# A change to a kernel

A Trainium2 kernel in raw Bass. Each change is traced through the code before it is run; then its result is given, and at the end why.

## The inputs

From the reference program:

~~~python
kernel_name = 'mk_adaln_attn_ffn_d1_seqx_r8_e28fe4'
~~~

The reference program's inputs, by name, type and shape:

~~~text
x: float32 [8, 128, 512]
itok_B_3_7: int32 [8]
itok_B_0_23: int32 [8]
L0_cond_weight: float32 [8, 512, 512]
L0_attn_wq: float32 [512, 512]
L0_attn_wk: float32 [128, 512]
L0_attn_wv: float32 [128, 512]
L0_attn_wo: float32 [512, 512]
L0_cond2_W: float32 [512, 512]
L0_cond2_b: float32 [512]
L0_cond2_lora_As: float32 [32, 512, 16]
L0_cond2_lora_Bs: float32 [32, 16, 512]
L0_ffn_gate_q: int32 [1376, 512]
L0_ffn_gate_scale: float32 [1376]
L0_ffn_gate_A: float32 [512, 32]
L0_ffn_gate_B: float32 [32, 1376]
L0_ffn_up_q: int32 [1376, 512]
L0_ffn_up_scale: float32 [1376]
L0_ffn_up_A: float32 [512, 32]
L0_ffn_up_B: float32 [32, 1376]
L0_ffn_down_q: int32 [512, 1376]
L0_ffn_down_scale: float32 [512]
L0_ffn_down_A: float32 [1376, 32]
L0_ffn_down_B: float32 [32, 512]
~~~

## The kernel

This version passes the check below. Parts that the changes do not touch are left out, as marked.

~~~python
from contextlib import ExitStack
import concourse.bass as bass
from concourse import mybir
ALU = mybir.AluOpType
ACT = mybir.ActivationFunctionType
AX_X = mybir.AxisListType.X
F32 = mybir.dt.float32
F32R = mybir.dt.float32r
BF16 = mybir.dt.bfloat16
I32 = mybir.dt.int32
P = 128
H = 512
KB = H // P
B, S = 8, 128
HALVES = 2
NB = B // HALVES
T = NB * S
NH, NKV, HD = 32, 8, 16
GROUPS = NH // NKV
PAIRS = NKV // 2
QK_SCALE = HD ** -0.5
ADAPTERS, SLOTS, R2 = 8, 32, 16
R = 32
I_TILES = 11
IP = I_TILES * P
PROJ = 6
Q_ZERO, Q_STEP, LR_SCALE, LORA_SCALE = 7.5, 0.005, 0.02, 2.0
D_CHUNKS = (I_TILES + 1) // 2
W_CHUNKS = I_TILES + D_CHUNKS
U_CHUNKS = W_CHUNKS - I_TILES % 2
PROJ_BANK = (4, 5, 6, 7, 0, 2)
ROT = 1 + GROUPS
S_BANK = (4, 5, 3)
ST_BANK = (6, 7)
LATE = D_CHUNKS - 3
ORDER = [x for s in range(8 * NB) for x in [("scores", s)] + ([("max", s // 8 - 1)] if s > 8 and s % 8 == 1 else [])]
ORDER.append(("max", NB - 1))
LEAD = 14
ON = NB - 1 + GROUPS
ST_ORDER = [0, 2, 4, 6, 1, 3, 5, 7]
MASKED = -1e30
REC = 0
KSEL_AT = (2, 4)
EVACUATE_AT = 3
NORMALISE_AT = 1
SPLIT_AT = 2
SHIFT_AT = 6
RECIPROCALS_AT = (28, 29, 30, 31)
VALUES_AT = (0, 2)
WARM = (8, 12, 12, 3, 2, 10)
def adaln_attn_ffn(nc, xT, ids, cond_w, proj_w, wo_w, c2_w, c2_b, c2_A, c2_B, gu_q, dn_q, scales,
                   gA, uA, gB, uB, dA, dB, rope_tab, causal, eye, key_rows, head_cols, out):
    with ExitStack() as ctx:
        def sb(name, shape, dt):
            return ctx.enter_context(nc.sbuf_tensor(name, shape, dt))
        def sem(name):
            return ctx.enter_context(nc.semaphore(name))
        bank = [ctx.enter_context(nc.psum_tensor(f"bank{k}", [P, T], F32)) for k in range(8)]
        projw = sb("projw", [P, 2, KB, PROJ * P], F32R)
        wow = sb("wow", [P, 2, KB, H], F32R)
        guA = sb("guA", [P, 2, KB, 4, R], F32R)
        guB = sb("guB", [P, 2, IP], F32R)
        dnA = sb("dnA", [P, I_TILES, 4, R], F32R)
        dnB = sb("dnB", [P, H], F32R)
        headsel = sb("headsel", [NH, NKV, P], F32R)
        rope = sb("rope", [P, 2, S], F32)
        maskq = sb("maskq", [P, NB * S], BF16)
        eyef = sb("eyef", [P, P], F32)
        eyeb = sb("eyeb", [P, P], BF16)
        keyrow = sb("keyrow", [P, 4], F32)
        headcol = sb("headcol", [NH, GROUPS], F32)
        headrow = sb("headrow", [NH, NKV], F32)
        ones2 = sb("ones2", [P, 2, 32], F32)
        scale = sb("scale", [P, 2 * I_TILES + KB], F32)
        bias2 = sb("bias2", [P, KB], F32)
        ids_sb = sb("ids_sb", [1, 2 * B], I32)
        xres = sb("xres", [P, KB, T], F32)
        with nc.sbuf_tensor("qlm0", [P, GROUPS, T], F32R) as qlm0:
            pass
        stage = sb("stage", [P, 4, 1024], F32)
        wf = sb("wf", [P, 2, 1024], F32R)
        vpad = sb("vpad", [P, NB, NKV, 32], F32)
        slots = sb("slots", [P, 8, T], F32)
        nrm = sb("nrm", [P, 2, T], F32)
        pv = sb("pv", [P, T], F32)
        khi = sb("khi", [P, 2, T], F32R)
        mx = sb("mx", [P, 2, NKV, GROUPS], F32)
        loraA = sb("loraA", [P, NB, KB, R2], F32)
        loraB = sb("loraB", [P, H], F32)
        lorah = sb("lorah", [P, T], F32)
        xc = sb("xc", [P, 2, KB, T], F32R)
        with nc.sbuf_tensor("rawp", [P, KB, PROJ * P], F32) as raw_proj:
            pass
        arena = sb("arena", [P, 3 * 4096], F32R)
        att = xc
        qhh = arena[:, 0:4096].rearrange("p (t j n) -> p t j n", t=2, j=GROUPS)
        x1 = arena[:, 0:4096].rearrange("p (a k n) -> p a k n", a=2, k=KB)
        khl = arena[:, 4096:8192].rearrange("p (g n) -> p g n", g=NKV)
        ksel = arena[:, 8192:12288].rearrange("p (g n) -> p g n", g=NKV)
        xb = arena[:, 4096:8192].rearrange("p (a k n) -> p a k n", a=2, k=KB)
        w2 = arena[:, 8192:12288].rearrange("p (a k n) -> p a k n", a=2, k=KB)
        z = arena[:, 11264:12288].rearrange("p (w n) -> p w n", w=2)
        xcf = xc[:, :, :, :].rearrange("p a k n -> p (a k n)")
        stage_flat = stage[:, :, :].rearrange("p a n -> p (a n)")
        slots_flat = slots[:, :, :].rearrange("p a n -> p (a n)")
        adapter = [stage_flat[:, 0:2048], stage_flat[:, 2048:4096], slots_flat[:, 2048:4096], slots_flat[:, 0:2048]]
        raw_w2 = stage_flat[:, 0:2048].rearrange("p (k n) -> p k n", k=KB)
        raw_wo = stage_flat[:, 2048:4096].rearrange("p (k n) -> p k n", k=KB)
        raw_B = stage_flat[:, 2048:2048 + IP]
        raw_dB = stage_flat[:, 2048 + IP:2048 + IP + H]
        raw_dA = stage_flat[:, 2048 + IP:2048 + IP + I_TILES * R].rearrange("p (n r) -> p n r", r=R)
        raw_guA = stage_flat[:, 2048:3072].rearrange("p (w k c r) -> p w k c r", w=2, k=KB, c=4)
        U_SLOT = (2, 3, 6, 7)
        R_SLOT = (2, 4, 5, 6, 7)
        kdup = (slots[:, 3, :], nrm[:, 1, :])
        qlm = (qlm0[:, :, :], wf[:, :, :].rearrange("p a n -> p (a n)").rearrange("p (j n) -> p j n", j=GROUPS))
        def hid(n, part):
            if n < 4:
                return xcf[:, 1024 * n + 512 * part:1024 * n + 512 * part + 512]
            at = (1024 * (n - 4) if n < 8 else 8192 + 1024 * (n - 8)) + 512 * part
            return arena[:, at:at + 512]
        def f(ap):
            return ap.bitcast(F32)
        def wi(m):
            return (m + 2) % 4
        wi_uses = [len([m for m in range(W_CHUNKS) if wi(m) == s]) for s in range(4)]
        def wait_convert(eng, i, m):
            s = wi(m)
            eng.wait_ge(s_wi[s], 16 * (i * wi_uses[s] + m // 4 + 1))
            if 2 <= m < I_TILES + 2:
                eng.wait_ge(s_gu, i * I_TILES + m - 1)
            elif m >= I_TILES + 2:
                eng.wait_ge(s_dn, i * D_CHUNKS + m - I_TILES - 1)
        s_wi = [sem(f"s_wi{n}") for n in range(4)]
        s_gu = sem("s_gu")
        s_dn = sem("s_dn")
        s_wc = [sem(f"s_wc{n}") for n in range(NB)]
        s_x = [sem(f"s_xin{n}") for n in range(NB)]
        s_ids = sem("s_ids")
        s_rawp = [sem(f"s_rawp{n}") for n in range(KB)]
        s_condb = sem("s_condb")
        s_w2raw = sem("s_w2raw")
        s_raw = [sem(f"s_raw{n}") for n in range(4)]
        s_c2 = sem("s_c2")
        s_zeros = sem("s_zeros")
        s_la = sem("s_la")
        s_lb = sem("s_lb")
        s_reshi = sem("s_reshi")
        s_reslo = sem("s_reslo")
        s_wolo = sem("s_wolo")
        s_w2lo = sem("s_w2lo")
        s_w2hi = sem("s_w2hi")
        s_wf = sem("s_wf")
        s_wfu = sem("s_wfu")
        s_hlo = sem("s_hlo")
        s_t = sem("s_t")
        s_y = sem("s_y")
        s_out = [sem(f"s_out{n}") for n in range(HALVES)]
        s_const = sem("s_const")
        s_projhi = sem("s_projhi")
        s_cond = sem("s_cond")
        s_xchi = sem("s_xchi")
        s_rope = sem("s_rope")
        s_kdup = [sem(f"s_kdup{n}") for n in range(2)]
        s_km = sem("s_km")
        s_sel = sem("s_sel")
        s_ksel = [sem(f"s_ksel{n}") for n in range(2)]
        s_ksin = sem("s_ksin")
        s_krope = sem("s_krope")
        s_projlo = sem("s_projlo")
        s_qhi = sem("s_qhi")
        s_proj = sem("s_proj")
        s_vT = sem("s_vT")
        s_on = sem("s_on")
        s_onlast = sem("s_onlast")
        s_ahi = sem("s_ahi")
        s_ST = sem("s_ST")
        s_pused = sem("s_pused")
        s_exp = sem("s_exp")
        s_x1 = sem("s_x1")
        s_x1hi = sem("s_x1hi")
        s_xbhi = sem("s_xbhi")
        s_g = sem("s_g")
        s_th = sem("s_th")
        s_h = sem("s_h")
        s_hhi = sem("s_hhi")
        s_h1 = sem("s_h1")
        s_tgu = sem("s_tgu")
        s_sw = sem("s_sw")
        s_sin = sem("s_sin")
        s_cos = sem("s_cos")
        s_alo = sem("s_alo")
        s_p = sem("s_p")
        s_x1lo = sem("s_x1lo")
        s_init = sem("s_init")
        s_headrow = sem("s_headrow")
        s_xclo = sem("s_xclo")
        s_khi = sem("s_khi")
        s_klo = sem("s_klo")
        s_qlo = sem("s_qlo")
        s_S = sem("s_S")
        s_max = sem("s_max")
        s_mT = sem("s_mT")
        s_shift = sem("s_shift")
        s_shift2 = sem("s_shift2")
        s_pv = sem("s_pv")
        s_rec = sem("s_rec")
        s_vtr = sem("s_vtr")
        s_v = sem("s_v")
        s_wo = sem("s_wo")
        s_lh = sem("s_lh")
        s_lhs = sem("s_lhs")
        s_xblo = sem("s_xblo")
        s_zp = sem("s_zp")
        s_zhi = sem("s_zhi")
        s_z = sem("s_z")
        s_u = sem("s_u")
        s_dl = sem("s_dl")
        s_dno = sem("s_dno")
        block = ctx.enter_context(nc.Block())
        @block.sync
        def _(sp):
            def load_adapter(i, b):
                a = sp.value_load(ids_sb[0:1, i * NB + b:i * NB + b + 1], min_val=0, max_val=ADAPTERS - 1)
                sp.dma_start(adapter[b], cond_w[bass.ds(a, 1)].rearrange("a p n -> p (a n)")).then_inc(s_wc[b], 16)
            def load_x(i):
                for b in range(NB):
                    sp.dma_start(xres[:, :, S * b:S * b + S], xT[i, :, :, S * b:S * b + S]).then_inc(s_x[b], 16)
            load_x(0)
            sp.dma_start(ids_sb[:, :], ids).then_inc(s_ids, 16)
            sp.wait_ge(s_ids, 16)
            for i in range(HALVES):
                if i == 0:
                    for b in range(NB):
                        load_adapter(0, b)
                    for k in range(KB):
                        sp.dma_start(raw_proj[:, k, :], proj_w[:, PROJ * P * k:PROJ * P * (k + 1)]).then_inc(s_rawp[k], 16)
                if i == 0:
                    sp.wait_ge(s_condb, 2)
                    sp.dma_start(stage_flat[:, 2048:4096], wo_w).then_inc(s_raw[0], 16)
                sp.wait_ge(s_krope, i + 1)
                for t in range(2):
                    for r in range(2):
                        sp.dma_start(kdup[t][64 * r:64 * r + 64, :],
                                     slots[64 * t:64 * t + 64, 2, :]).then_inc(s_kdup[t], 16)
                if i:
                    sp.wait_ge(s_c2, i * KB)
                sp.wait_ge(s_zeros, 4)
                for b in range(NB):
                    a = sp.value_load(ids_sb[0:1, B + i * NB + b:B + i * NB + b + 1], min_val=0, max_val=SLOTS - 1)
                    sp.dma_start(loraA[:, b, :, :].rearrange("p k r -> p (k r)"),
                                 c2_A[bass.ds(a, 1)].rearrange("a p n -> p (a n)")).then_inc(s_la, 16)
                    sp.dma_start(loraB[32 * b:32 * b + R2, :],
                                 c2_B[bass.ds(a, 1)].rearrange("a r n -> r (a n)")).then_inc(s_lb, 16)
                def load_w2():
                    sp.wait_ge(s_ST, (i + 1) * 8 * NB)
                    sp.dma_start(stage_flat[:, 0:2048], c2_w).then_inc(s_w2raw, 16)
                if i:
                    load_w2()
                else:
                    for r, parts in enumerate([[(0, gB), (IP, dB)], [(0, uB), (IP, dA)], [(0, gA), (512, uA)]]):
                        sp.wait_ge(s_reshi, (1, 3, 7)[r])
                        if r:
                            sp.wait_ge(s_reslo, 2 * r)
                        else:
                            sp.wait_ge(s_wolo, 1)
                        for at, src in parts:
                            sp.dma_start(stage_flat[:, 2048 + at:2048 + at + src.shape[1]],
                                         src).then_inc(s_raw[r + 1], 16)
                        if r == 0:
                            load_w2()
                    sp.wait_ge(s_reshi, 8)
                    sp.wait_ge(s_reslo, 5)
                for m in range(W_CHUNKS):
                    s = wi(m)
                    if m < 2:
                        sp.wait_ge(s_condb, i * (NB - 1) + 2)
                    elif m < 4:
                        sp.wait_ge(s_w2lo, i * KB + KB)
                        sp.wait_ge(s_w2hi, i * KB + KB)
                    else:
                        sp.wait_ge(s_wf, i * W_CHUNKS + m - 3)
                        sp.wait_ge(s_wfu, i * U_CHUNKS + m - 3)
                    n = 512 if m == W_CHUNKS - 1 and I_TILES % 2 else 1024
                    src = gu_q[m] if m < I_TILES else dn_q[m - I_TILES, :, 0:n]
                    sp.dma_start(stage[:, s, 0:n].bitcast(I32), src).then_inc(s_wi[s], 16)
                if i + 1 < HALVES:
                    sp.wait_ge(s_wf, (i + 1) * W_CHUNKS)
                    sp.wait_ge(s_wfu, (i + 1) * U_CHUNKS)
                    load_adapter(i + 1, 0)
                    load_adapter(i + 1, 1)
                    sp.wait_ge(s_hlo, (i + 1) * I_TILES)
                    sp.wait_ge(s_t, (i + 1) * KB)
                    load_x(i + 1)
                    load_adapter(i + 1, 2)
                for k in range(KB):
                    sp.wait_ge(s_y, i * KB + k + 1)
                    sp.dma_start(out[i, :, k], slots[:, k, :]).then_inc(s_out[i], 16)
                if i + 1 < HALVES:
                    sp.wait_ge(s_out[i], KB * 16)
                    load_adapter(i + 1, 3)
            for i in range(HALVES):
                sp.wait_ge(s_out[i], KB * 16)
        @block.scalar
        def _(act):
            for dst, src in ((rope[:, :, :], rope_tab), (maskq[:, :], causal), (eyef[:, :], eye),
                             (keyrow[:, :], key_rows), (headcol[:, :], head_cols), (scale[:, :], scales),
                             (bias2[:, :], c2_b)):
                act.dma_start(dst, src).then_inc(s_const, 16)
            def project_hi(k):
                act.wait_ge(s_rawp[k], 16)
                nc.scalar.activation(projw[:, 0, k, :], raw_proj[:, k, :], ACT.Copy).then_inc(s_projhi, 1)
            def resident_hi(r):
                act.wait_ge(s_raw[r], 16 if r == 0 else 32)
                if r == 0:
                    nc.scalar.activation(wow[:, 0, :, :], raw_wo, ACT.Copy).then_inc(s_reshi, 1)
                elif r == 1:
                    nc.scalar.activation(guB[:, 0, :], raw_B, ACT.Copy).then_inc(s_reshi, 1)
                    nc.scalar.activation(dnB[:, :], raw_dB, ACT.Copy).then_inc(s_reshi, 1)
                elif r == 2:
                    nc.scalar.activation(guB[:, 1, :], raw_B, ACT.Copy).then_inc(s_reshi, 1)
                    for c in (0, 1, 3):
                        nc.scalar.activation(dnA[:, :, c, :], raw_dA, ACT.Copy).then_inc(s_reshi, 1)
                else:
                    nc.scalar.activation(guA[:, :, :, :, :], raw_guA, ACT.Copy).then_inc(s_reshi, 1)
            for i in range(HALVES):
                if i == 0:
                    project_hi(0)
                for k in range(KB):
                    act.wait_ge(s_cond, i * KB + k + 1)
                    nc.scalar.activation(xc[:, 0, k, :], bank[k][:, :], ACT.Copy).then_inc(s_xchi, 1)
                if i == 0:
                    for k in range(1, KB):
                        project_hi(k)
                    resident_hi(0)
                    act.wait_ge(s_const, 16 * 7)
                def k_hi(t):
                    act.wait_ge(s_kdup[t], 32 * (i + 1))
                    nc.scalar.activation(khi[64:128, t, :], kdup[t][64:128, :], ACT.Copy).then_inc(s_khi, 1)
                def k_masked(t):
                    act.wait_ge(s_klo, i * 2 + t + 1)
                    for g in range(4):
                        nc.scalar.activation(khl[:, 4 * t + g, :], kdup[t], ACT.Copy,
                                             scale=keyrow[:, g:g + 1]).then_inc(s_km, 1)
                def q_hi(j):
                    act.wait_ge(s_rope, i * GROUPS + j + 1)
                    if i == 0 and j == 0:
                        act.wait_ge(s_projlo, KB)
                    for t in range(2):
                        for r in (t, 1 - t):
                            nc.scalar.activation(qhh[64 * r:64 * r + 64, t, j, :], slots[64 * t:64 * t + 64, 4 + j, :],
                                                 ACT.Copy).then_inc(s_qhi, 1)
                k_hi(0)
                k_hi(1)
                k_masked(0)
                q_hi(0)
                k_masked(1)
                act.wait_ge(s_proj, i * PROJ + PROJ)
                nc.scalar.activation(nrm[:, 0, :], bank[PROJ_BANK[-1]][:, :], ACT.Copy).then_inc(s_vT, 1)
                for j in range(1, GROUPS):
                    q_hi(j)
                def copy_shift(b):
                    act.wait_ge(s_shift, i * NB + b + 1)
                    nc.scalar.activation(qlm[1][64:64 + NH, :, S * b:S * b + S],
                                         f(qlm[0][64:64 + NH, :, S * b:S * b + S]), ACT.Copy).then_inc(s_shift2, 1)
                def evacuate(b):
                    act.wait_ge(s_pused, i * 8 + 2 * b + 2)
                    if b:
                        act.wait_ge(s_on, i * (NB - 1) + b)
                    nc.scalar.activation(pv[:, :], bank[0][:, :], ACT.Copy).then_inc(s_pv, 1)
                def attention_hi(b):
                    act.wait_ge(s_on, i * (NB - 1) + b + 1)
                    nc.scalar.activation(att[:, 0, :, S * b:S * b + S],
                                         nrm[:, b % 2, :].rearrange("p (j n) -> p j n", j=GROUPS),
                                         ACT.Copy).then_inc(s_ahi, 1)
# ... lines 376 to 400 left out
                for k in range(KB):
                    act.wait_ge(s_x1, i * KB + k + 1)
                    nc.scalar.activation(x1[:, 0, k, :], xres[:, k, :], ACT.Copy).then_inc(s_x1hi, 1)
                if i == 0:
                    resident_hi(2)
                    resident_hi(3)
                def convert(m):
                    if m == W_CHUNKS - 1 and I_TILES % 2:
                        return
                    wait_convert(act, i, m)
                    nc.scalar.activation(wf[:, m % 2, 512:1024], stage[:, wi(m), 512:1024].bitcast(I32), ACT.Copy,
                                         bias=-Q_ZERO).then_inc(s_wfu, 1)
# ... lines 413 to 418 left out
                def tanh(n):
                    act.wait_ge(s_g, i * I_TILES + n + 1)
                    nc.scalar.activation(slots[:, 4 + n % 2, :], slots[:, n % 2, :], ACT.Tanh,
                                         scale=0.5).then_inc(s_th, 1)
                def hidden_hi(n):
                    act.wait_ge(s_h, i * I_TILES + n + 1)
                    nc.scalar.activation(hid(n, 0), slots[:, U_SLOT[n % 4], :], ACT.Copy).then_inc(s_hhi, 1)
                for n in range(I_TILES):
                    gate, up = bank[4 * (n % 2)], bank[4 * (n % 2) + 1]
                    convert(n + 2)
                    act.wait_ge(s_gu, i * I_TILES + n + 1)
                    if n >= 2:
                        act.wait_ge(s_h1, i * I_TILES + n - 1)
                    nc.scalar.activation(slots[:, n % 2, :], gate[:, :], ACT.Copy,
                                         scale=scale[:, n:n + 1]).then_inc(s_tgu, 1)
                    if n >= 4:
                        act.wait_ge(s_hlo, i * I_TILES + n - 3)
                    nc.scalar.activation(slots[:, U_SLOT[n % 4], :], up[:, :], ACT.Copy,
                                         scale=scale[:, I_TILES + n:I_TILES + n + 1]).then_inc(s_tgu, 1)
# ... lines 438 to 447 left out
        def _(pool):
# ... lines 449 to 457 left out
            nc.gpsimd.tensor_tensor(wow[:, 1, :, :], raw_wo, f(wow[:, 0, :, :]), ALU.subtract).then_inc(s_wolo, 1)
            for i in range(HALVES):
                def rotate(t):
                    x, sw = slots[:, R_SLOT[t], :], slots[:, t % 2, :]
                    pool.wait_ge(s_sw, i * ROT + t + 1)
                    sw3 = sw.rearrange("p (b n) -> p b n", b=NB)
                    sin = rope[:, 1:2, :].broadcast_to([P, NB, S])
                    nc.gpsimd.tensor_tensor(sw3, sw3, sin, ALU.mult).then_inc(s_sin, 1)
                    pool.wait_ge(s_sin, i * GROUPS + t)
                    pool.wait_ge(s_cos, i * ROT + t + 1)
                    nc.gpsimd.tensor_tensor(x, x, sw, ALU.add).then_inc(s_rope, 1)
# ... lines 469 to 480 left out
                def normalise(b):
                    pool.wait_ge(s_pv, i * (NB - 1) + b + 1)
                    pool.wait_ge(s_rec, i * 16 + 4 * b + 4)
                    nc.gpsimd.tensor_tensor(nrm[:, b % 2, :], pv[:, :], nrm[:, b % 2, :], ALU.mult).then_inc(s_on, 1)
                def attention_lo(b):
                    pool.wait_ge(s_ahi, i * ON + b + 1)
                    nc.gpsimd.tensor_tensor(att[:, 1, :, S * b:S * b + S],
                                            nrm[:, b % 2, :].rearrange("p (j n) -> p j n", j=GROUPS),
                                            f(att[:, 0, :, S * b:S * b + S]), ALU.subtract).then_inc(s_alo, 1)
# ... lines 490 to 511 left out
                for k in range(KB):
                    pool.wait_ge(s_x1hi, i * KB + k + 1)
                    nc.gpsimd.tensor_tensor(x1[:, 1, k, :], xres[:, k, :], f(x1[:, 0, k, :]),
                                            ALU.subtract).then_inc(s_x1lo, 1)
                for n in range(I_TILES):
                    pool.wait_ge(s_hhi, i * I_TILES + n + 1)
                    nc.gpsimd.tensor_tensor(hid(n, 1), slots[:, U_SLOT[n % 4], :], f(hid(n, 0)),
                                            ALU.subtract).then_inc(s_hlo, 1)
        @block.vector
        def _(dve):
# ... lines 522 to 529 left out
            def resident_lo(r):
                sub = nc.vector.tensor_tensor
                dve.wait_ge(s_reshi, (1, 3, 7, 8)[r])
                if r == 3:
                    sub(guA[:, :, :, 2, :], raw_guA[:, :, :, 2, :], f(guA[:, :, :, 0, :]),
                        ALU.subtract).then_inc(s_reslo, 1)
                    return
                sub(guB[96:128, r - 1, :], raw_B[96:128], f(guB[96:128, r - 1, :]), ALU.subtract).then_inc(s_reslo, 1)
                if r == 1:
                    sub(dnB[96:128, :], raw_dB[96:128], f(dnB[96:128, :]), ALU.subtract).then_inc(s_reslo, 1)
                else:
                    sub(dnA[:, :, 2, :], raw_dA, f(dnA[:, :, 0, :]), ALU.subtract).then_inc(s_reslo, 1)
            def project_lo(k):
                dve.wait_ge(s_projhi, k + 1)
                nc.vector.tensor_tensor(projw[:, 1, k, :], raw_proj[:, k, :], f(projw[:, 0, k, :]),
                                        ALU.subtract).then_inc(s_projlo, 1)
            for i in range(HALVES):
                if i == 0:
                    project_lo(0)
                for k in range(KB):
                    dve.wait_ge(s_xchi, i * KB + k + 1)
                    nc.vector.tensor_tensor(xc[:, 1, k, :], bank[k][:, :], f(xc[:, 0, k, :]),
                                            ALU.subtract).then_inc(s_xclo, 1)
                if i == 0:
                    for k in range(1, KB):
                        project_lo(k)
                def rotate(t):
                    ps = bank[PROJ_BANK[t]]
                    dve.wait_ge(s_proj, i * PROJ + t + 1)
                    if t == 2:
                        dve.wait_ge(s_krope, i + 1)
                    if t >= 3:
                        dve.wait_ge(s_rope, i * GROUPS + t - 2)
                    nc.vector.stream_shuffle(slots[:, t % 2, :], ps[:, :],
                                             [16 * (p // 16) + (p + 8) % 16 for p in range(32)]).then_inc(s_sw, 1)
                    cos = rope[:, 0:1, :].broadcast_to([P, NB, S])
                    nc.vector.tensor_tensor(slots[:, R_SLOT[t], :].rearrange("p (b n) -> p b n", b=NB),
                                            ps[:, :].rearrange("p (b n) -> p b n", b=NB), cos,
                                            ALU.mult).then_inc(s_cos, 1)
                def rotate_k():
                    x, sw = slots[:, R_SLOT[0], :], slots[:, 0, :]
                    sw3 = sw.rearrange("p (b n) -> p b n", b=NB)
                    dve.wait_ge(s_sw, i * ROT + 1)
                    nc.vector.tensor_tensor(sw3, sw3, rope[:, 1:2, :].broadcast_to([P, NB, S]),
                                            ALU.mult).then_inc(s_ksin, 1)
                    dve.wait_ge(s_ksin, i + 1)
                    dve.wait_ge(s_cos, i * ROT + 1)
                    nc.vector.tensor_tensor(x, x, sw, ALU.add).then_inc(s_krope, 1)
                def k_lo(t):
                    dve.wait_ge(s_khi, i * 2 + t + 1)
                    nc.vector.tensor_tensor(kdup[t][64:128, :], kdup[t][64:128, :], f(khi[64:128, t, :]),
                                            ALU.subtract).then_inc(s_klo, 1)
                def q_lo(j):
                    dve.wait_ge(s_qhi, i * 16 + 4 * j + 3)
                    for t in range(2):
                        nc.vector.tensor_tensor(qlm[t][0:64, j, :], slots[64 * t:64 * t + 64, 4 + j, :],
                                                f(qhh[64 * t:64 * t + 64, t, j, :]), ALU.subtract).then_inc(s_qlo, 1)
                def maxima(s):
                    b, j, t = s // 8, s % 8 // 2, s % 2
                    at = S_BANK[ORDER.index(("scores", s)) % 3]
                    dve.wait_ge(s_S, i * 32 + s + 1)
                    nc.vector.tensor_reduce(mx[:, b % 2, 4 * t:4 * t + 4, j],
                                            bank[at][:, :].rearrange("p (g k) -> p g k", g=4),
                                            AX_X, ALU.max).then_inc(s_max, 1)
                def store_shift(b):
                    dve.wait_ge(s_mT, i * NB + b + 1)
                    at = S_BANK[ORDER.index(("max", b)) % 3]
                    mt = bank[at][0:NH, 0:S].rearrange("h (o q) -> h o q", o=1).broadcast_to([NH, GROUPS, S])
                    sel = headcol[:, :].rearrange("h (j o) -> h j o", o=1).broadcast_to([NH, GROUPS, S])
                    nc.vector.tensor_tensor(qlm[0][64:64 + NH, :, S * b:S * b + S], mt, sel,
                                            ALU.mult).then_inc(s_shift, 1)
                def reciprocal(b, j):
                    if j == 0:
                        dve.wait_ge(s_pused, i * 8 + 2 * b + 2)
                        if b >= 2:
                            dve.wait_ge(s_alo, i * ON + b - 1)
                    nc.vector.reciprocal(nrm[:, b % 2, S * j:S * j + S], bank[1 + b % 2][:, S * j:S * j + S]).then_inc(s_rec, 1)
                rotate(0)
                rotate_k()
                rotate(1)
                rotate(2)
                k_lo(0)
                k_lo(1)
                rotate(3)
                rotate(4)
                def read(n):
                    kind, at = ORDER[n]
                    (maxima if kind == "scores" else store_shift)(at)
                q_lo(0)
                read(0)
                read(1)
                q_lo(1)
                read(2)
                read(3)
                q_lo(2)
                for n in range(4, 8):
                    read(n)
                q_lo(3)
                for n in range(8, 11):
                    read(n)
                dve.wait_ge(s_vtr, i + 1)
                vt = bank[1][:, :].rearrange("p (b m c d) -> p b m c d", b=NB, m=PAIRS, c=2)
                vp = vpad[:, :, :, :].rearrange("p b (m c) n -> p b m c n", c=2)
                for c in range(2):
                    nc.vector.tensor_copy(vp[:, :, :, c, 16 * c:16 * c + 16], vt[:, :, :, c, :]).then_inc(s_v, 1)
                todo = [(b, j) for b in range(NB - 1) for j in range(GROUPS)]
                for n in range(11, len(ORDER)):
                    read(n)
                    if n in RECIPROCALS_AT:
                        reciprocal(*todo.pop(0))
                for b, j in todo:
                    reciprocal(b, j)
                b = NB - 1
                for j in range(GROUPS):
                    reciprocal(b, j)
                    dve.wait_ge(s_rec, i * 16 + 4 * b + j + 1)
                    nc.vector.tensor_tensor(nrm[:, b % 2, S * j:S * j + S], bank[0][:, S * j:S * j + S],
                                            nrm[:, b % 2, S * j:S * j + S], ALU.mult).then_inc(s_onlast, 1)
                if i == 0:
                    resident_lo(1)
                for k in range(KB):
                    dve.wait_ge(s_wo, i * KB + k + 1)
                    nc.vector.tensor_tensor(xres[:, k, :], bank[4 + k][:, :], xres[:, k, :],
                                            ALU.add).then_inc(s_x1, 1)
                if i == 0:
                    resident_lo(2)
                    resident_lo(3)
                for b in range(NB):
                    dve.wait_ge(s_lh, i * NB + b + 1)
                    nc.vector.tensor_scalar(lorah[32 * b:32 * b + R2, S * b:S * b + S],
                                            bank[4][32 * b:32 * b + R2, 0:S], LORA_SCALE, None,
                                            ALU.mult).then_inc(s_lhs, 1)
                for k in range(KB):
                    dve.wait_ge(s_xbhi, i * KB + k + 1)
                    nc.vector.scalar_tensor_tensor(out=xb[:, 1, k, :], in0=bank[k][:, :], scalar=bias2[:, k:k + 1],
                                                   in1=f(xb[:, 0, k, :]), op0=ALU.add,
                                                   op1=ALU.subtract).then_inc(s_xblo, 1)
                def low_rank(k, w, ps):
                    dve.wait_ge(s_zp, i * 3 + k + 1)
                    nc.vector.tensor_copy(z[:, w, :], ps[:, :]).then_inc(s_zhi, 1)
                    dve.wait_ge(s_zhi, i * 3 + k + 1)
                    nc.vector.tensor_tensor(z[R:2 * R, w, :], ps[R:2 * R, :], f(z[R:2 * R, w, :]),
                                            ALU.subtract).then_inc(s_z, 1)
                def convert(m):
                    wait_convert(dve, i, m)
                    nc.vector.tensor_scalar(wf[:, m % 2, 0:512], stage[:, wi(m), 0:512].bitcast(I32), -Q_ZERO, None,
                                            ALU.add).then_inc(s_wf, 1)
                def hidden(n):
                    g, u, th = slots[:, n % 2, :], slots[:, U_SLOT[n % 4], :], slots[:, 4 + n % 2, :]
                    dve.wait_ge(s_th, i * I_TILES + n + 1)
                    nc.vector.scalar_tensor_tensor(out=th, in0=th, scalar=1.0, in1=g, op0=ALU.add,
                                                   op1=ALU.mult).then_inc(s_h1, 1)
                    dve.wait_ge(s_h1, i * I_TILES + n + 1)
                    dve.wait_ge(s_u, i * I_TILES + n + 1)
                    nc.vector.scalar_tensor_tensor(out=u, in0=th, scalar=0.5, in1=u, op0=ALU.mult,
                                                   op1=ALU.mult).then_inc(s_h, 1)
                convert(0)
                convert(1)
                low_rank(0, 0, bank[5])
                low_rank(1, 1, bank[6])
                for n in range(I_TILES):
                    gl, ul = bank[4 * (n % 2) + 2], bank[4 * (n % 2) + 3]
                    g, u = slots[:, n % 2, :], slots[:, U_SLOT[n % 4], :]
                    convert(n + 2)
                    dve.wait_ge(s_tgu, i * 2 * I_TILES + 2 * n + 1)
                    nc.vector.scalar_tensor_tensor(out=g, in0=gl[:, :], scalar=LR_SCALE, in1=g, op0=ALU.mult,
                                                   op1=ALU.add).then_inc(s_g, 1)
                    dve.wait_ge(s_tgu, i * 2 * I_TILES + 2 * n + 2)
                    nc.vector.scalar_tensor_tensor(out=u, in0=ul[:, :], scalar=LR_SCALE, in1=u, op0=ALU.mult,
                                                   op1=ALU.add).then_inc(s_u, 1)
                    if n:
                        hidden(n - 1)
                hidden(I_TILES - 1)
                for m in range(I_TILES + 2, LATE + I_TILES + 1):
                    convert(m)
                low_rank(2, 0, bank[0])
                for m in range(LATE + I_TILES + 1, W_CHUNKS):
                    convert(m)
                for k in range(KB):
                    dve.wait_ge(s_dl, i * KB + k + 1)
                    nc.vector.scalar_tensor_tensor(out=slots[:, k, :], in0=bank[k][:, :], scalar=LR_SCALE,
                                                   in1=xres[:, k, :], op0=ALU.mult, op1=ALU.add).then_inc(s_t, 1)
                for k in range(KB):
                    dve.wait_ge(s_t, i * KB + k + 1)
                    dve.wait_ge(s_dno, i * KB + k + 1)
                    nc.vector.scalar_tensor_tensor(out=slots[:, k, :], in0=bank[4 + k][:, :],
                                                   scalar=scale[:, 2 * I_TILES + k:2 * I_TILES + k + 1],
                                                   in1=slots[:, k, :], op0=ALU.mult, op1=ALU.add).then_inc(s_y, 1)
        @block.tensor
        def _(pe):
            mm = nc.tensor.matmul
            def split3(ps, whi, wlo, xhi, xlo, start, stop):
                mm(ps, whi, xhi, start=start, stop=False)
                mm(ps, whi, xlo, start=False, stop=False)
                return mm(ps, wlo, xhi, start=False, stop=stop)
            def keep_warm(n, k):
                for _ in range(n):
                    mm(bank[k][:, :], eyeb[:, :], maskq[:, :], start=True, stop=True)
            pe.wait_ge(s_init, 3)
            keep_warm(WARM[0], 0)
            for i in range(HALVES):
                if i:
                    pe.wait_ge(s_t, i * KB)
                    keep_warm(WARM[1], 0)
                for b in range(NB):
                    pe.wait_ge(s_x[b], i * 16 + 16)
                    pe.wait_ge(s_wc[b], i * 16 + 16)
                    w = adapter[b].rearrange("p (k n) -> p k n", k=KB)
                    for o in range(KB):
                        for k in range(KB):
                            last = mm(bank[o][:, S * b:S * b + S], w[:, k, P * o:P * o + P],
                                      xres[:, k, S * b:S * b + S], start=(k == 0), stop=(k == KB - 1))
                        if b == NB - 1:
                            last.then_inc(s_cond, 1)
                    if b < NB - 1:
                        last.then_inc(s_condb, 1)
                def project(t, k):
                    last = split3(bank[PROJ_BANK[t]][:, :], projw[:, 0, k, P * t:P * t + P],
                                  projw[:, 1, k, P * t:P * t + P], xc[:, 0, k, :], xc[:, 1, k, :],
                                  k == 0, k == KB - 1)
                    if k == KB - 1:
                        last.then_inc(s_proj, 1)
                if i:
                    pe.wait_ge(s_y, i * KB)
                for k in range(KB):
                    pe.wait_ge(s_xclo, i * KB + k + 1)
                    if i == 0:
                        pe.wait_ge(s_projlo, k + 1)
                    for t in range(2):
                        project(t, k)
                def bank_read(n):
                    if n >= 3:
                        kind, at = ORDER[n - 3]
                        if kind == "scores":
                            pe.wait_ge(s_max, i * 32 + at + 1)
                        else:
                            pe.wait_ge(s_shift, i * NB + at + 1)
                    elif n == 0:
                        pe.wait_ge(s_cos, i * ROT + 2)
                def scores(s):
                    b, j, t = s // 8, s % 8 // 2, s % 2
                    n = ORDER.index(("scores", s))
                    ps = bank[S_BANK[n % 3]]
                    if b == 0:
                        pe.wait_ge(s_km, i * 8 + 4 * t + 4)
                        pe.wait_ge(s_qhi, i * 16 + 4 * j + 2 * t + 2)
                    bank_read(n)
                    mm(ps[:, :], eyeb[:, :], maskq[:, :], start=True, stop=False)
                    mm(ps[:, :], qhh[:, t, j, S * b:S * b + S], khl[:, 4 * t:4 * t + 4, S * b:S * b + S],
                       start=False, stop=True).then_inc(s_S, 1)
                def turn_max(b):
                    n = ORDER.index(("max", b))
                    bank_read(n)
                    pe.wait_ge(s_max, i * 32 + 8 * b + 8)
                    nc.tensor.transpose(bank[S_BANK[n % 3]][0:NH, 0:S],
                                        mx[:, b % 2, :, :].rearrange("p g j -> p (g j)"),
                                        eyef[:, :]).then_inc(s_mT, 1)
                def scores_turned(s):
                    b, g = s // 8, ST_ORDER[s % 8]
                    ps = bank[ST_BANK[s % 2]]
                    if b == 0:
                        pe.wait_ge(s_ksel[g // 4], i * 16 + 16)
                        pe.wait_ge(s_sel, (i + 1) * 16 * NB)
                        pe.wait_ge(s_qlo, i * 8 + 8)
                    if s % 8 == 0:
                        pe.wait_ge(s_shift, i * NB + b + 1)
                    if g // 4 and ST_ORDER.index(4) == s % 8:
                        pe.wait_ge(s_shift2, i * NB + b + 1)
# ... lines 798 to 803 left out
                def values(b, c):
# ... lines 805 to 817 left out
                    last.then_inc(s_pused, 1)
                for t in range(2, PROJ):
                    for k in range(KB):
                        project(t, k)
# ... lines 822 to 834 left out
                def issue(n):
                    kind, at = ORDER[n]
                    (scores if kind == "scores" else turn_max)(at)
# ... lines 838 to 861 left out
                for k in range(KB):
                    pe.wait_ge(s_w2lo, i * KB + k + 1)
                    pe.wait_ge(s_x1lo, i * KB + k + 1)
                    if k == KB - 1:
                        pe.wait_ge(s_la, (i + 1) * 16 * NB)
                        for b in range(NB):
                            for kk in range(KB):
                                last = mm(bank[4][32 * b:32 * b + R2, 0:S], loraA[:, b, kk, :],
                                          xres[:, kk, S * b:S * b + S], start=(kk == 0), stop=(kk == KB - 1),
                                          tile_position=(0, 32 * b))
                            last.then_inc(s_lh, 1)
# ... lines 873 to 890 left out
                for n in range(I_TILES):
# ... lines 892 to 903 left out
                    for w in range(2):
                        last = mm(ps[2 + w][:, :], guB[:, w, P * n:P * n + P], z[:, w, :], start=True, stop=True)
                    last.then_inc(s_gu, 1)
                pe.wait_ge(s_u, i * I_TILES + I_TILES - 1)
                for c in range(D_CHUNKS):
                    m = I_TILES + c
                    if c == LATE:
                        pe.wait_ge(s_hlo, (i + 1) * I_TILES)
                        for n in range(I_TILES):
                            wt = dnA[:, n, :, :].rearrange("p c r -> p (c r)")
# ... lines 914 to 923 left out
                    for n in range(2 * c, min(2 * c + 2, I_TILES)):
                        pe.wait_ge(s_hlo, i * I_TILES + n + 1)
                        for o in range(KB):
                            wt = wf[:, m % 2, 512 * (n % 2) + P * o:512 * (n % 2) + P * o + P]
# ... lines 928 to 933 left out
def kernel(**inputs):
    import numpy as np
    import ml_dtypes
    import concourse.bacc as bacc
    from concourse.bass_utils import run_bass_kernel_spmd
    a = {k: np.asarray(v) for k, v in inputs.items()}
    def blocks(w):
        return w.reshape(-1, P, w.shape[1]).transpose(1, 0, 2).reshape(P, -1)
    def pad(w, axis):
        n = IP - w.shape[axis]
        return np.pad(w, [(0, n if d == axis else 0) for d in range(w.ndim)])
    arrays = {}
    arrays["xT"] = a["x"].reshape(HALVES, T, KB, P).transpose(0, 3, 2, 1)
    arrays["ids"] = np.concatenate([a["itok_B_3_7"], a["itok_B_0_23"]]).reshape(1, 2 * B)
    arrays["cond_w"] = a["L0_cond_weight"].transpose(0, 2, 1).reshape(ADAPTERS, KB, P, H).transpose(
        0, 2, 1, 3).reshape(ADAPTERS, P, KB * H)
    wq = a["L0_attn_wq"].reshape(NKV, GROUPS, HD, H)
# ... lines 951 to 967 left out
    arrays["gA"] = blocks(np.tile(a["L0_ffn_gate_A"], (1, 4)))
    arrays["uA"] = blocks(np.tile(a["L0_ffn_up_A"], (1, 4)))
    arrays["gB"] = np.tile(pad(a["L0_ffn_gate_B"], 1), (4, 1))
    arrays["uB"] = np.tile(pad(a["L0_ffn_up_B"], 1), (4, 1))
    arrays["dA"] = blocks(pad(a["L0_ffn_down_A"], 0))
    arrays["dB"] = np.tile(a["L0_ffn_down_B"], (4, 1))
# ... lines 974 to 976 left out
    arrays["rope_tab"] = np.tile(np.stack([np.cos(angle), np.sin(angle) * sign], 1), (P // HD, 1, 1)).astype(np.float32)
    q, k = np.arange(S)[:, None], np.arange(S)[None, :]
    arrays["causal"] = np.tile(np.where(k <= q, 0.0, MASKED), (1, NB)).astype(ml_dtypes.bfloat16)
# ... lines 980 to 984 left out
    for name, v in arrays.items():
        v = np.ascontiguousarray(v)
        ins[f"in_{name}_dram"] = v
        aps[name] = nc.dram_tensor(f"in_{name}_dram", v.shape, mybir.dt.from_np(v.dtype), kind="ExternalInput").ap()
    out = nc.dram_tensor("out_0_dram", (HALVES, P, KB, T), F32, kind="ExternalOutput").ap()
# ... lines 990 to 994 left out
~~~

## The check

Each version is built for the chip and then run in the instruction-level simulator with its race detector on. The run must end, and the outputs must be finite and agree with the reference within bounds. A version can fail by a data race, a semaphore race, a deadlock, NaN or inf, wrong values, a read of memory that it has not written, or a refusal by the build. The simulator fills memory that was never written with NaN and refuses most reads of bytes that still belong to an earlier tile.

## Change 1, to the kernel above

~~~diff
--- before.py
+++ after.py
@@ -89,8 +89,9 @@
         loraB = sb("loraB", [P, H], F32)
         lorah = sb("lorah", [P, T], F32)
         xc = sb("xc", [P, 2, KB, T], F32R)
-        with nc.sbuf_tensor("rawp", [P, KB, PROJ * P], F32) as raw_proj:
+        with nc.sbuf_tensor("raw", [P, 8192], F32) as raw:
             pass
+        raw_proj = raw[:, 0:KB * PROJ * P].rearrange("p (k n) -> p k n", k=KB)
         arena = sb("arena", [P, 3 * 4096], F32R)
         att = xc
         qhh = arena[:, 0:4096].rearrange("p (t j n) -> p t j n", t=2, j=GROUPS)
@@ -103,7 +104,8 @@
         xcf = xc[:, :, :, :].rearrange("p a k n -> p (a k n)")
         stage_flat = stage[:, :, :].rearrange("p a n -> p (a n)")
         slots_flat = slots[:, :, :].rearrange("p a n -> p (a n)")
-        adapter = [stage_flat[:, 0:2048], stage_flat[:, 2048:4096], slots_flat[:, 2048:4096], slots_flat[:, 0:2048]]
+        places = [stage_flat[:, 0:2048], stage_flat[:, 2048:4096], raw[:, 4096:6144], raw[:, 6144:8192]]
+        adapter = [places, places[2:] + places[:2]]
         raw_w2 = stage_flat[:, 0:2048].rearrange("p (k n) -> p k n", k=KB)
         raw_wo = stage_flat[:, 2048:4096].rearrange("p (k n) -> p k n", k=KB)
         raw_B = stage_flat[:, 2048:2048 + IP]
@@ -222,17 +224,18 @@
         def _(sp):
             def load_adapter(i, b):
                 a = sp.value_load(ids_sb[0:1, i * NB + b:i * NB + b + 1], min_val=0, max_val=ADAPTERS - 1)
-                sp.dma_start(adapter[b], cond_w[bass.ds(a, 1)].rearrange("a p n -> p (a n)")).then_inc(s_wc[b], 16)
-            def load_x(i):
-                for b in range(NB):
-                    sp.dma_start(xres[:, :, S * b:S * b + S], xT[i, :, :, S * b:S * b + S]).then_inc(s_x[b], 16)
-            load_x(0)
+                sp.dma_start(adapter[i][b], cond_w[bass.ds(a, 1)].rearrange("a p n -> p (a n)")).then_inc(s_wc[b], 16)
+            def load_x(i, b):
+                sp.dma_start(xres[:, :, S * b:S * b + S], xT[i, :, :, S * b:S * b + S]).then_inc(s_x[b], 16)
             sp.dma_start(ids_sb[:, :], ids).then_inc(s_ids, 16)
+            load_x(0, 0)
             sp.wait_ge(s_ids, 16)
             for i in range(HALVES):
                 if i == 0:
                     for b in range(NB):
                         load_adapter(0, b)
+                        if b + 1 < NB:
+                            load_x(0, b + 1)
                     for k in range(KB):
                         sp.dma_start(raw_proj[:, k, :], proj_w[:, PROJ * P * k:PROJ * P * (k + 1)]).then_inc(s_rawp[k], 16)
                 if i == 0:
@@ -285,20 +288,19 @@
                     src = gu_q[m] if m < I_TILES else dn_q[m - I_TILES, :, 0:n]
                     sp.dma_start(stage[:, s, 0:n].bitcast(I32), src).then_inc(s_wi[s], 16)
                 if i + 1 < HALVES:
+                    sp.wait_ge(s_gu, (i + 1) * I_TILES)
+                    load_adapter(i + 1, 0)
+                    load_adapter(i + 1, 1)
+                    sp.wait_ge(s_t, (i + 1) * KB)
+                    for b in range(NB):
+                        load_x(i + 1, b)
                     sp.wait_ge(s_wf, (i + 1) * W_CHUNKS)
                     sp.wait_ge(s_wfu, (i + 1) * U_CHUNKS)
-                    load_adapter(i + 1, 0)
-                    load_adapter(i + 1, 1)
-                    sp.wait_ge(s_hlo, (i + 1) * I_TILES)
-                    sp.wait_ge(s_t, (i + 1) * KB)
-                    load_x(i + 1)
                     load_adapter(i + 1, 2)
+                    load_adapter(i + 1, 3)
                 for k in range(KB):
                     sp.wait_ge(s_y, i * KB + k + 1)
                     sp.dma_start(out[i, :, k], slots[:, k, :]).then_inc(s_out[i], 16)
-                if i + 1 < HALVES:
-                    sp.wait_ge(s_out[i], KB * 16)
-                    load_adapter(i + 1, 3)
             for i in range(HALVES):
                 sp.wait_ge(s_out[i], KB * 16)
         @block.scalar
@@ -734,7 +736,7 @@
                 for b in range(NB):
                     pe.wait_ge(s_x[b], i * 16 + 16)
                     pe.wait_ge(s_wc[b], i * 16 + 16)
-                    w = adapter[b].rearrange("p (k n) -> p k n", k=KB)
+                    w = adapter[i][b].rearrange("p (k n) -> p k n", k=KB)
                     for o in range(KB):
                         for k in range(KB):
                             last = mm(bank[o][:, S * b:S * b + S], w[:, k, P * o:P * o + P],
~~~

### Trace

1. The diff in order.
 - Hunk 1: `rawp` [P, 4, 768] F32 (12 KiB a partition) becomes `raw` [P, 8192] F32 (32 KiB), opened and closed before `arena`. `raw_proj` becomes a view of columns 0:3072.
 - Hunk 2: adapters 2 and 3 leave `slots_flat` for `raw[:, 4096:6144]` and `raw[:, 6144:8192]`. `adapter` is now indexed by half, and half 1 has the pairs swapped.
 - Hunk 3: `load_adapter` uses `adapter[i][b]`. `load_x` takes one b. The first loads are interleaved.
 - Hunk 4: the end-of-half loads wait on `s_gu`, then `s_t`, then `s_wf`/`s_wfu`. The `s_hlo` wait goes. `load_adapter(i + 1, 3)` moves ahead of the output stores, and the wait on `s_out[i]` after the stores goes.
 - Hunk 5: PE reads `adapter[i][b]`.

2. Space and shape. `raw` is released by the `pass`, and `arena` (12288 × 4 = 48 KiB) is taken next, as with `rawp`. 32 KiB is less than 48 KiB, so the peak does not grow. `raw` column c lies on `arena` column c. Each place is 2048 F32 columns, which `rearrange("p (k n) -> p k n", k=KB)` turns into 4 × 512. The dtype is F32 like `xres`, so the fp32 matmul keeps its operand types. `raw_proj` is still [P, 4, 768], at arena columns 0:3072, and does not meet 4096:8192.

3. Half 0 loads. Adapter 0 goes to stage 0:2048, adapter 1 to stage 2048:4096, adapters 2 and 3 to arena 4096:8192. Who writes arena 4096:8192 next? `khl`, in `k_masked`, which waits for `s_klo`. That follows `s_khi`, `s_kdup`, `s_krope` and `s_proj`, and PE issues its first `project` after all four condition passes. The Trainium skill's TensorE page says matmuls complete in program order, so the adapters are read by then. Closed. The `wo_w` load into stage 2048:4096 waits `s_condb` >= 2, which counts b = 0 and 1, and adapter 1 is b = 1. Closed.

4. The interleaved x loads each increment their own `s_x[b]`, and PE waits `s_x[b]` >= 16 and `s_wc[b]` >= 16. The ids load is followed by `sp.wait_ge(s_ids, 16)` before the first `value_load`. Moving `load_x(0, 0)` behind the ids DMA changes no wait.

5. Half 1, adapters 0 and 1 into arena 4096:8192. The previous tenant is `xb`. `sp.wait_ge(s_gu, 11)` is met by the last gate/up matmul group, after the PE work that reads `xb`. Does `hid` go there? n = 4..7 gives columns 0:4096, n = 8..10 gives 8192:11264, and `z` is 11264:12288. None touches 4096:8192. DVE's read of `xb[:, 0]` for `s_xblo` comes ahead of its gate work, on which the `s_gu` chain depends. Closed on the printed lines.

6. Half 1, x loads without `s_hlo`. The last reader of `xres` in the half is the DVE instruction that increments `s_t`, and SP waits `s_t` >= 4. The earlier readers after the `s_x1` update (ACT for `s_x1hi`, Pool for `s_x1lo`, PE for `s_lh`) lie behind it: PE waits for `s_x1lo` and the low-rank result before the work that ends in `s_dl`. The old `s_hlo` wait also guarded `slots` 4..7, which no longer receive an adapter. PE also waits `s_hlo` >= 11 at `c == LATE`, so nothing is lost there.

7. Half 1, adapters 2 and 3 into stage 0:4096. SP waits `s_wf` >= 17 and `s_wfu` >= 16 (W_CHUNKS = 11 + 6 = 17; U_CHUNKS = 17 - 1). Those are all the converts that read `stage`. Closed.
 Question: chunk loads m = 0, 1 of half 1 go to stage slots 2 and 3, now adapter 3, yet their wait is `s_condb` >= 1 × 3 + 2 = 5, counting only b = 0 and 1. Is adapter 3 still being read? SP has by then passed `sp.wait_ge(s_krope, 2)`, which comes after half 1's `s_proj`, after all condition passes. `load_w2` also waits `s_ST` >= 64. Closed. `qlm0` over stage 0:2048 is written by `q_lo`, later than `s_qhi`, so adapter 2 is read by then.

8. The removed wait. At the end of half 0 SP issues `sp.dma_start(out[i, :, k], slots[:, k, :]).then_inc(s_out[i], 16)` for k = 0..3, reading slots 0..3. The removed lines were `sp.wait_ge(s_out[i], KB * 16)` and `load_adapter(i + 1, 3)`. Their chain was: `s_out[0]` = 64, then the adapter 3 load, `s_wc[3]`, PE's b = 3 pass, `s_cond`, and everything in half 1 after it. So they also held half 1's writers of slots 0..3 behind the stores.

9. Who writes slots 0..3 first in half 1? DVE's `rotate(0)`: `nc.vector.stream_shuffle(slots[:, t % 2, :], ...)` into slot 0, then the cosine product into `slots[:, R_SLOT[0], :]`, slot 2. Its only wait is `s_proj` >= 1 × 6 + 0 + 1 = 7.
 Following that back: PE's `project(0, 3)` waits `s_xclo` >= 8 and `s_y` >= 4. `s_xclo` waits on `s_xchi`, then `s_cond`, then `s_x[b]` >= 32 and `s_wc[b]` >= 32, plus `s_t` >= 4. All four x loads and all four adapter loads are now issued ahead of the stores, so none of their increments says anything about a store.

10. Could another line close it? `s_y` orders the producer of the stored data before the store, not the store's read before the next writer. The printed DVE loop has no `s_out` wait. The printed PE lines from the start of half 1 to `project(0, k)`, and ACT's opening copies, have none either. SP's own next `s_out` wait is the loop after both halves. Queue order does not help: the Trainium skill's DMA page makes only the completion semaphore a guarantee, and the overwriter is DVE, on another queue. Left-out lines at the tails of the ACT and PE halves cannot be judged; no printed line supplies the edge.

11. Slot 3 has the same exposure: it is `kdup[0]`, and SP's half 1 duplication DMA writes it after `s_krope` >= 2, again without `s_out[0]`. `rotate(1)` writes slots 1 and 4 on the same terms.

12. Weighing. The new adapter places and `raw` close on every printed line, as do the reordered x loads. The unordered pair is the half 0 output DMA reading `slots[:, 0, :]` against half 1's `stream_shuffle` writing it. The missing edge is there on every schedule, so a race detector should report it even if the stores usually finish during the condition passes. Wrong output values would be only a possible consequence. The forecast is a data race on `slots` at the start of half 1.

Verdict before the run: it fails with a data race (chance of passing: 6 in 100).

### Result

The version failed with a data race.

~~~text
RaceCondition: Single-core race (core 0)
WRITE(slots) without proper synchronization with prior op READ(slots) that updates s_out0 to 16, but this WRITE only waited on s_out0 >= 0. The prior op is SDMA packets on HWDGE queue of SP (qSPDynamicHW) engines 0,1,2,3,4,5,6,7,8,9,10,11,12,13,14,15 (#58 on engine 0).
Prior Instruction I-316 :  SP DMACopy wait:S[s_y]>=1 out=[dt.float32@out_0_dram_set:[[2048, 128], [1, 512]]] in=[dt.float32@slots_set:[[4096, 128], [1, 512]]] queue=qSPDynamicHW mode=Copy oob_is_err=True cce_op=AluOpType.bypass single_packet=False ant_dge_precooked=True  update:S[s_out0]+=16
Current Instruction I-1836 : DVE StreamShuffle wait:S[s_proj]>=7 out=[dt.float32@slots_set:[[4096, 128], [1, 512]]] in=[dt.float32@bank4_set:[[512, 128], [1, 512]]] mask=(8, 9, 10, 11, 12, 13, 14, 15, 0, 1, 2, 3, 4, 5, 6, 7, 24, 25, 26, 27, 28, 29, 30, 31, 16, 17, 18, 19, 20, 21, 22, 23)  update:S[s_sw]++1
~~~

## Trying a fix

Steps 8 to 10 found this: I-316 is the half 0 store of slot 0, raising `s_out0` to 16, and I-1836 is half 1's `rotate(0)`, waiting only `s_proj` >= 7. DVE needs all four stores' completion, 64, before its first slot write; that also covers step 11.

~~~diff
--- before.py
+++ after.py
@@ -558,4 +558,6 @@
                 def rotate(t):
                     ps = bank[PROJ_BANK[t]]
+                    if i and t == 0:
+                        dve.wait_ge(s_out[i - 1], KB * 16)
                     dve.wait_ge(s_proj, i * PROJ + t + 1)
                     if t == 2:
~~~

Four stores add 16 each, so 64 means every read of slots 0..3 has ended. DVE queue order covers `rotate(1)`; `s_sw` covers Pool, and `s_krope` covers the duplication into slot 3. No deadlock is expected: the stores wait only on half 0's `s_y`, and SP issues them before any half 1 wait. The loads stay early and no space is added. A hidden conflict in left-out lines over the new adapter places remains the main risk. Chance of passing: 90 in 100.

The patched version passed the check.

The pass confirms that the wait before `rotate(0)` closes the reported race in the simulator; the patched version was not run on a chip. It cures the fault and keeps the early loads. What it gives up is any overlap of half 1's first rotation with half 0's stores. All four stores share `s_out[0]`, so a wait on the stores of slots 0 and 2 alone would need separate semaphores.

## Why change 1 failed

The deciding rule is the Trainium skill's on DMA: only the full completion count shows that a transfer is done. Before the change, the removed `sp.wait_ge(s_out[i], KB * 16)` stood ahead of the last adapter load, and PE's wait for that load carried the order on to DVE. The changed version has no such order, on a chip either, so a late store could send out half 1's bytes; how often was not measured.

The trace in hindsight. The forecast was right, and steps 8 to 10 decided it. Step 11's exposures of slots 3 and 1 are not in the message, but they follow from the printed lines, and the patched version closes both, because its wait stands ahead of `rotate(1)` and of the `s_krope` increment on DVE. Slot 3's exposure is narrower than step 11 says: its writer is a DMA on the stores' own queue, and within one ring a later packet's write comes after an earlier packet's read, so the two are unordered only where their packets run on different engines. Of the two slots that step 11 gives to `rotate(1)`, slot 4 meets no store, since the stores read slots 0 to 3. Step 5 says that the printed lines close it, but it leaned on left-out lines for PE's reads of `xb`, and step 6 on those between the low-rank result and `s_dl`; the pass of the patched version supports those placements in the simulator.

To carry over. When a change drops a wait on a DMA's completion semaphore, or moves work out from behind it, list every later writer of the bytes that the DMA reads and every later use of the bytes that it writes, and find, for each, what still orders it after that access. For a compute engine a wait that carries the full completion count is enough.
